# A change to a kernel

A Trainium2 kernel in raw Bass. Each change is traced through the code before it is run; then its result is given, and at the end why.

## The inputs

From the reference program:

~~~python
kernel_name = 'mk_vit_tower_d2_tok_img1024_r4_d8ce14'
~~~

The reference program's inputs, by name, type and shape:

~~~text
x: float32 [16, 3, 96, 96]
L0_tok_W_lin: float32 [256, 768]
L0_tok_b_lin: float32 [256]
L0_tok_class_token: float32 [1, 1, 256]
L0_tok_position_embeddings: float32 [1, 37, 256]
L0_attn_w_q: float32 [256, 1024]
L0_attn_w_k: float32 [256, 1024]
L0_attn_w_v: float32 [256, 1024]
L0_attn_w_o: float32 [1024, 256]
L0_attn_rel_bias_table: float32 [32, 16]
L0_ffn_router_w: float32 [7, 256]
L0_ffn_w_gate: float32 [7, 256, 1024]
L0_ffn_w_up: float32 [7, 256, 1024]
L0_ffn_w_down: float32 [7, 1024, 256]
L0_ffn_sw_gate: float32 [1, 256, 1024]
L0_ffn_sw_up: float32 [1, 256, 1024]
L0_ffn_sw_down: float32 [1, 1024, 256]
L1_attn_W_delta: float32 [256, 256]
L1_attn_b_delta: float32 [256]
L1_attn_W_value: float32 [256, 256]
L1_attn_b_value: float32 [256]
L1_ffn_W_r: float32 [256, 256]
L1_ffn_W_k: float32 [256, 256]
L1_ffn_W_v: float32 [256, 256]
L1_ffn_mu_r: float32 [256]
L1_ffn_mu_k: float32 [256]
~~~

## The kernel

This version passes the check below. Parts that the changes do not touch are left out, as marked.

~~~python
import math
from contextlib import ExitStack
import numpy as np
import concourse.bass as bass
from concourse import mybir
F32 = mybir.dt.float32
F32R = mybir.dt.float32r
ACT = mybir.ActivationFunctionType
ALU = mybir.AluOpType
AX = mybir.AxisListType
P = 128
B = 16
# ... lines 13 to 15 left out
T = NP + 1
N = B * T
D = 256
KD = D // P
FP = 3 * PATCH * PATCH
KF = FP // P
HEADS = 16
# ... lines 23 to 26 left out
REL = 2 * T - 1
MR = 48
# ... lines 29 to 33 left out
NC = N // C
BC = B // C
NPC = BC * NP
PAIRS = B // 2
# ... lines 38 to 71 left out
def pat(a, off, *dims):
    return bass.AP(a.tensor, a.offset + off, [list(a.ap[0])] + [list(d) for d in dims])
def vit_tower(nc, blocks, par, const, table, w_q, w_k, w_v, w_o, w_gate, w_up, w_down, w_l1, out):
    ctx = ExitStack()
    with ctx:
# ... lines 77 to 82 left out
        hT = sb("hT", KD * N)
# ... lines 84 to 97 left out
        ones = sb("ones_over_d", P)
        zero = sb("zeros", P)
        blank = sb("blank_rows", 2 * D)
        small = sb("small", 24)
# ... lines 102 to 107 left out
        brows = nc.dram_tensor("bias_rows", (HEADS, MR * REL), F32).ap()
# ... lines 109 to 158 left out
        XW = B * (T + 1)
# ... lines 160 to 170 left out
        r1 = L1W + 4 * KD * N
        assert rx + (E + 2) * R + TT * D <= r1 and E * N <= rx + E * R
        rcb = cb[:, CB_R:CB]
        comb, count = vreg[:, r1:r1 + 40], vreg[:, r1 + 40:r1 + 41]
        row_f, tok_w = vreg[:, r1 + 41:r1 + 51], vreg[:, r1 + 56:r1 + 66]
        L1AT = (HID // 2, HID + HID // 2, W1 + HID // 2, W1 + HID + HID // 2)
        def last_w(i, k, m):
            o = (L1AT[i] if i < 4 else 2 * W1 + KH // 2 * D) + k * D + m * P
            return ws[:, o:o + P]
        tmp = [vreg[:, o:o + KD * N] for o in [L1W + k * KD * N for k in range(4)] + [0, KD * N]]
        silu_k, prod_k = ptb[:, 2 * NC:4 * NC], sreg[:, 4 * G:4 * G + 2 * NC]
        silu_b, prod_b, wprod_b = (sreg[:, k * 2 * NC:(k + 1) * 2 * NC] for k in range(3))
        route = sreg[:, 4 * G + 2 * NC:3072]
        ex, sel = route[:, 0:35], route[:, 265:305]
        bias_t = ptb[0:HEADS, 0:REL]
        cbe = ptb[:, 0:N]
        ident = cb[:, CB_ID:CB_ID + P]
        XT = [(0, 4, 4, 0), (4, 8, 7, 0), (8, 10, 7, 0)]
        assert XT[-1][1] == TT * KD
        LG0, POS0, TOT0 = 0, 48, 88
        def route_bank(t):
            return 7 if t < TA else 6
        count_i = ctx.enter_context(nc.sbuf_tensor("count_i", [P, 1], mybir.dt.int32))
# ... lines 194 to 200 stand in the diff
            "d_zero d_rows d_x1 d_x2 xt_mm xt_ok sel_set pos_mm count_set rows_set acc_ok "
            "g_mm g_silu g_mul g_hi g_lo xg_mm g_xh g_xl g_y y_ok r_scaled mixed spread_mm hot_ok slot_ok yw_hi yw_lo merged "
            "b_mm b_silu b_mul b_hi b_lo b_dn "
            "rt_mm rt_shift rt_exp dve_chain comb_set cb_mm cb_ev "
            "up_lo dn0_hi dn0_lo gu_mm silu_ok gate_mul "
            "weighted cbe_set hid_hi hid_lo dn_mm moe_mm ra_mm ra_sig "
            "mix_mul mixr_mul mix_ok rk_mm r_sig k_relu k_sq vv_mm gated out_ok out0_ok").split()}
        d_patch = [sem(f"d_patch{i}") for i in range(KF)]
        d_late = [sem(f"d_late{i}") for i in range(C)]
        d_vm = [sem(f"d_vm{i}") for i in range(C)]
        d_w = [sem(f"d_w{i}") for i in range(3)]
        w_hi = [sem(f"w_hi{i}") for i in range(3)]
        w_lo = [sem(f"w_lo{i}") for i in range(3)]
        HALVES = ("g0", "u0", "g1", "u1")
        PARTS = HALVES + ("dn",)
        d_e = {n: sem(f"d_{n}") for n in PARTS}
        hi_e = {n: sem(f"hi_{n}") for n in PARTS}
        lo_e = {n: sem(f"lo_{n}") for n in PARTS}
        d_y = [sem(f"d_y{i}") for i in range(2)]
        d_back = [sem(f"d_back{t}") for t in range(TT)]
        def bank(k, cols=512, off=0):
            return ps[:, k, off:off + cols]
        def slot_rows(a, e, n=1):
# ... lines 224 to 256 left out
        def mean_bank(L, c):
            if L == 2:
                return bank(4 + 2 * c, NC)
            if (L, c) == (0, 1):
                return bank(7, NC)
            return bank(6, NC, P) if L == 1 and c == 1 else bank(2 * c, NC)
# ... lines 263 to 268 left out
        def rows_of(a, c, m):
            return a[:, m * N + c * NC:m * N + (c + 1) * NC]
        block = ctx.enter_context(nc.Block())
        @block.sync
        def _(sp):
            for k in range(KF):
                r = slice(k * FB, (k + 1) * FB)
                sp.dma_start(vreg[:, r], blocks[:, r]).then_inc(d_patch[k], 16)
            sp.dma_start(pb[:], par).then_inc(s["d_par"], 16)
            for i in range(C):
                r = slice(KF * FB + i * KF // C * NPC, KF * FB + (i + 1) * KF // C * NPC)
                sp.dma_start(vreg[:, r], blocks[:, r]).then_inc(d_late[i], 16)
            sp.dma_start(cb[:, 0:CB_ID], const[:, 0:CB_ID]).then_inc(s["d_bias_in"], 16)
            sp.dma_start(tb[0:BUCKETS, :], table).then_inc(s["d_bias_in"], 16)
            def gather_tokens(g, *pieces):
                at = 0
                for o, n in pieces:
                    sp.dma_start(pat(xv, 2 * KD * P * (g - 3) + at, [P, 2 * KD], [1, n]).bitcast(F32),
                                 pat(xs[:], o, [NT, 2 * KD], [1, n]).bitcast(F32)).then_inc(s["d_xv"], 16)
                    at += n
            def part(p):
                return ws[:, p * W1:(p + 1) * W1]
            def rows(w, k):
                return w.rearrange("(k p) n -> p k n", p=P)
            sp.dma_start(part(2).rearrange("p (k n) -> p k n", k=KD), rows(w_v, KD)).then_inc(d_w[2], 16)
            sp.dma_start(part(1).rearrange("p (k n) -> p k n", k=KD), rows(w_k, KD)).then_inc(d_w[1], 16)
            sp.dma_start(part(0).rearrange("p (k n) -> p k n", k=KD), rows(w_q, KD)).then_inc(d_w[0], 16)
# ... lines 296 to 303 stand in the diff
                             bass.AP(brows.tensor, brows.offset + T - 1, [[REL - 1, MR], [MR * REL, HEADS], [1, T]])
                             ).then_inc(s["d_bias"], 16)
            sp.wait_ge(w_lo[2], 1)
            sp.wait_ge(s["up_lo"], 1)
            sp.wait_ge(s["v_mm"], 1)
            sp.dma_start(part(2).rearrange("p (k n) -> p k n", k=HP), rows(w_o, HP)).then_inc(d_w[2], 16)
            def evicted(g):
                sp.wait_ge(s["v_ev_act"], g + 1)
                sp.wait_ge(s["v_ev_dve"], g + 1)
            def move(c, pair, to, rows):
                sp.dma_start(v_all[to:to + rows.shape[0], pair * INNER:(pair + 1) * INNER], rows).then_inc(d_vm[c], 16)
            def evicted_rows(g, r0, n):
                return v_rows_of(V_PAIR[g], r0, n) if V_PAIR[g] is not None else sq[r0:r0 + n, 0:INNER]
            def move_torn(g, i):
                r = torn(i)
                move(1, 6, r.start, evicted_rows(g, 3 * T, r.stop - r.start))
            evicted(0)
            move(0, 1, 0, evicted_rows(0, T, MR))
            evicted(1)
            move(0, 2, VR - MR, evicted_rows(1, T2 - MR, MR))
            sp.wait_ge(s["ln_lo"], 2)
            gather_tokens(3, (3 * T, 2 * T), (8 * T, T), (TORN * T + torn(2).start, T - torn(2).start))
            gather_tokens(4, (13 * T, 3 * T), (TORN * T + torn(1).start, GIVEN))
            sp.wait_ge(s["gap_set"], 4)
            evicted(2)
            move(1, 4, VR - MR, evicted_rows(2, T2 - MR, MR))
            move_torn(2, 0)
            evicted(3)
            move(0, 1, T2, evicted_rows(3, 0, MR))
            move(0, 2, 0, evicted_rows(3, T, MR))
            move(1, 4, 0, evicted_rows(3, T2, MR))
# ... lines 335 to 337 left out
            move(1, 6, VR - MR, evicted_rows(4, T2 - MR, MR))
# ... lines 339 to 359 left out
            sp.wait_ge(s["const_set"], 7)
# ... lines 361 to 410 left out
            def send(m0, m1, c):
                sp.dma_start(out.rearrange("(m p) n -> p m n", p=P)[:, m0:m1, c * NC:(c + 1) * NC],
                             chunk(tmp[5], c)[:, m0:m1, :]).then_inc(s["d_out"], 16)
# ... lines 414 to 421 left out
        def _(pool):
            g = nc.gpsimd
            g.memset(zero[:], 0.0).then_inc(s["const_set"], 1)
            g.memset(ones[:], 1.0 / D).then_inc(s["const_set"], 1)
            g.memset(eps[:], EPS).then_inc(s["const_set"], 1)
            for a in (xnf, xh, xl):
                g.memset(pat(a[:], N, [NT, KD], [1, NT - N]).bitcast(F32), 0.0).then_inc(s["const_set"], 1)
            g.memset(bias[0:QR, :], 0.0).then_inc(s["gap_set"], 1)
            g.memset(sreg[0:QR, 0:3 * SC], 0.0).then_inc(s["gap_set"], 1)
            g.memset(blank[0:SP, :], 0.0).then_inc(s["const_set"], 1)
            for pair in (PPC + 1, PPC + 2):
                g.memset(v_all[0:VR, pair * INNER:(pair + 1) * INNER], 0.0).then_inc(s["gap_set"], 1)
            def sum_tokens(L, c):
                pool.wait_ge(s["h_ready"], 4 * L + 2 * c + KD)
                g.tensor_tensor(rows_of(sq, c, 0), rows_of(hT, c, 0), rows_of(hT, c, 1), ALU.add).then_inc(s["stat_sum"], 1)
            def sum_squares(L, c):
                pool.wait_ge(s["ln_sq"], centred(L, c) + 1)
                g.tensor_tensor(rows_of(sq, c, 0), rows_of(sq, c, 0), rows_of(sq, c, 1), ALU.add).then_inc(s["stat_sum"], 1)
# ... lines 440 to 462 left out
            for t in range(2 * HP + 1):
# ... lines 464 to 468 left out
                if t >= 1:
# ... lines 470 to 472 left out
                    g.tensor_tensor(sc, sc, pat(stat[0:QR, :], (u % 3) * 24 + 16, [1, 8], [0, T]),
                                    ALU.mult).then_inc(s["normed"], 1)
# ... lines 475 to 518 left out
            with pool.Else():
                def dense_expert(e):
                    def weigh(u):
                        pool.wait_ge(s["gate_mul"], e * 16 + (u + 1 - BACK))
                        pool.wait_ge(s["hid_lo"], e * 16 + (u - 1 - BACK))
                        g.tensor_tensor(wprod_b[:, (u % 2) * NC:(u % 2 + 1) * NC],
                                        prod_b[:, (u % 2) * NC:(u % 2 + 1) * NC],
                                        cbe[:, (u // 8) * NC:(u // 8 + 1) * NC], ALU.mult).then_inc(s["weighted"], 1)
# ... lines 527 to 550 left out
                g.memset(small[:, 16:17], 0.0).then_inc(s["xg_mm"], E - 1)
# ... lines 552 to 555 left out
            for c in range(C):
                for m in range(KD):
                    pool.wait_ge(s["ln_xn"], 8 + 2 * c + m)
                    g.tensor_scalar(pat(tmp[4], m * N + c * NC, [T, BC], [1, T]),
                                    pat(xnf[:], m * XW + c * BC * (T + 1), [T + 1, BC], [1, T]),
                                    small[:, 4 + m:5 + m], None, ALU.mult).then_inc(s["mixr_mul"], 1)
            for i, (m, c) in enumerate(MC[:3]):
                r = slice(m * N + c * NC, m * N + (c + 1) * NC)
                pool.wait_ge(s["gated"], i + 1)
                g.tensor_tensor(tmp[5][:, r], hT[:, r], tmp[2][:, r], ALU.add).then_inc(s["out0_ok"], 1)
        @block.scalar
        def _(act):
# ... lines 568 to 578 left out
            for k in range(FULL, KF):
                act.wait_ge(d_patch[k], 16)
                a.activation(wh[:, k * D:(k + 1) * D], wlin_s(k), ACT.Copy).then_inc(s["tok_hi"], 1)
                a.activation(patch_h[:, patch_at(k, 0)], patch_s(k, 0), ACT.Copy).then_inc(s["tok_hi"], 1)
            for k in range(FULL, KF):
                act.wait_ge(d_late[k // (KF // C)], 16)
                a.activation(patch_h[:, patch_at(k, 1)], patch_s(k, 1), ACT.Copy).then_inc(s["tok_hi"], 1)
            def preload(func, j):
                a.activation(small[:, 8 + j:9 + j], eps[:, 0:1], func)
            def square(L, c):
                if (L, c) in FINE:
                    for m in range(KD):
                        act.wait_ge(s["ln_xc"], centred(L, c) + m + 1)
                        a.activation(rows_of(sq, c, m), rows_of(xc, c, m), ACT.Square).then_inc(s["ln_sq"], 1)
                else:
                    act.wait_ge(s["ln_xc"], centred(L, c) + 1)
                    a.activation(chunk(sq[:], c), chunk(xc[:], c), ACT.Square).then_inc(s["ln_sq"], 1)
# ... lines 596 to 607 left out
            act.wait_ge(s["const_set"], 6)
            square(0, 0)
# ... lines 610 to 614 left out
            act.wait_ge(s["tok_mm"], 4)
# ... lines 616 to 618 left out
            square(0, 1)
# ... lines 620 to 674 left out
            square(1, 0)
# ... lines 676 to 697 left out
            for u in range(FRONT):
                silu(0, u)
                if u == 0:
                    shared_high(0)
                    square(1, 1)
# ... lines 703 to 761 left out
            with act.If(act.value_load(count_i[0:1, 0:1]) <= HELD):
# ... lines 763 to 820 left out
                square(2, 0)
                back_high(3)
            with act.Else():
# ... lines 824 to 840 left out
                square(2, 0)
            def sigmoid_tables():
                a.preload_act_table_set("sigmoid_and_others")
            def delta(c, m):
# ... lines 845 to 847 left out
                a.activation(tmp[0][:, r], bank(4 + i, NC), ACT.Sigmoid,
                             bias=pb[:, PB_BD + m:PB_BD + m + 1]).then_inc(s["ra_sig"], 1)
                act.wait_ge(s["ra_sig"], 2 * i + 1)
                a.activation(tmp[2][:, r], tmp[0][:, r], ACT.Copy, scale=-1.0, bias=1.0).then_inc(s["ra_sig"], 1)
            def previous(c, m):
                act.wait_ge(s["ln_xn"], 8 + 2 * c + m)
                a.activation(pat(tmp[1], m * N + c * NC, [T, BC], [1, T]),
                             pat(xnf[:], m * XW + c * BC * (T + 1), [T + 1, BC], [1, T]),
                             ACT.Copy, scale=small[:, 6 + m:7 + m]).then_inc(s["mix_mul"], 1)
            def relu_first(c):
                act.wait_ge(s["rk_mm"], 4 * c + 2)
                a.activation(chunk(tmp[1], c), pat(bank(2 * c), 0, [512, KD], [1, NC]),
                             ACT.Relu).then_inc(s["k_relu"], 1)
            def receptance(c):
                for m in range(KD):
                    i = KD * c + m
                    act.wait_ge(s["rk_mm"], 4 * c + 3 + m)
                    a.activation(tmp[0][:, m * N + c * NC:m * N + (c + 1) * NC], bank(4 + i, NC),
                                 ACT.Sigmoid).then_inc(s["r_sig"], 1)
            log_exp_tables()
            root(2, 0)
            sigmoid_tables()
            delta(0, 0)
            square(2, 1)
            log_exp_tables()
            root(2, 1)
            sigmoid_tables()
# ... lines 875 to 882 stand in the diff
            previous(0, 1)
            root(3, 1)
            previous(1, 0)
            previous(1, 1)
            relu_first(0)
            sigmoid_tables()
            receptance(0)
            relu_first(1)
            receptance(1)
        @block.vector
        def _(dve):
            v = nc.vector
            chain = [0]
            def link(ins):
                chain[0] += 1
                ins.then_inc(s["dve_chain"], 1)
                dve.wait_ge(s["dve_chain"], chain[0])
            def sub(o, x, hi):
                return v.tensor_tensor(o, x, hi.bitcast(F32), ALU.subtract)
            def columns_low(p, h, ready):
                dve.wait_ge(w_hi[p], ready)
                sub(columns(wl, p, h), columns(ws, p, h), columns(wh, p, h)).then_inc(w_lo[p], 1)
            def patch_low(k, c, split):
                dve.wait_ge(s["tok_hi"], split)
                sub(patch_l[:, patch_at(k, c)], patch_s(k, c), patch_h[:, patch_at(k, c)]).then_inc(s["tok_lo"], 1)
            SPLIT0 = 2 * (KF - FULL)
            for k in range(FULL, KF):
                r = slice(k * D, (k + 1) * D)
                dve.wait_ge(s["tok_hi"], 2 * (k - FULL) + 1)
                sub(wl[:, r], wlin_s(k), wh[:, r]).then_inc(s["tok_lo"], 1)
                patch_low(k, 0, 2 * (k - FULL) + 2)
            dve.wait_ge(s["d_par"], 16)
# ... lines 915 to 921 stand in the diff
                v.scalar_tensor_tensor(out=pat(hT[:], m * N + c * NC + 1, [T, BC], [1, NP]),
                                       in0=bank(4 + i, NPC).rearrange("p (b n) -> p b n", b=BC),
                                       scalar=pb[:, PB_BLIN + m:PB_BLIN + m + 1],
                                       in1=pat(pb[:], PB_POS + m * T + 1, [0, BC], [1, NP]),
                                       op0=ALU.add, op1=ALU.add).then_inc(s["h_ready"], 1)
            def centre(L, c):
                dve.wait_ge(s["ln_mean"], 2 * L + c + 1)
                if (L, c) in FINE:
                    for m in range(KD):
                        v.tensor_tensor(rows_of(xc, c, m), rows_of(hT, c, m), mean_bank(L, c),
                                        ALU.subtract).then_inc(s["ln_xc"], 1)
                else:
                    v.tensor_tensor(chunk(xc[:], c), chunk(hT[:], c), pat(mean_bank(L, c), 0, [0, KD], [1, NC]),
                                    ALU.subtract).then_inc(s["ln_xc"], 1)
            def normal(L, c):
                dve.wait_ge(s["ln_rs"], 2 * L + c + 1)
                if (L, c) in FINE:
                    for m in range(KD):
                        v.tensor_tensor(xnf[:, m * NT + c * NC:m * NT + (c + 1) * NC], rows_of(xc, c, m),
                                        rstd[:, c * NC:(c + 1) * NC], ALU.mult).then_inc(s["ln_xn"], 1)
                else:
                    v.tensor_tensor(chunk(xnf[:], c, NT), chunk(xc[:], c), pat(rstd[:], c * NC, [0, KD], [1, NC]),
                                    ALU.mult).then_inc(s["ln_xn"], 1)
# ... lines 945 to 948 left out
                dve.wait_ge(s["v_mm"], 2 * g + 2)
                v.tensor_copy(v_half(g, 1), ps[0:V_ROWS[g], v_bank(g, 1), :]).then_inc(s["v_ev_dve"], 1)
            embedded(0)
            embedded(1)
            patch_low(FULL, 1, SPLIT0 + 1)
            patch_low(FULL + 1, 1, SPLIT0 + 2)
            centre(0, 0)
            patch_low(FULL + 2, 1, SPLIT0 + 3)
            patch_low(FULL + 3, 1, SPLIT0 + 4)
            columns_low(2, 1, 1)
            dve.wait_ge(s["bias_mm"], 1)
            v.tensor_copy(bias_t, bank(5, REL)[0:HEADS, :]).then_inc(s["bias_ev"], 1)
            normal(0, 0)
            embedded(2)
            embedded(3)
            low(0, 0)
            columns_low(1, 0, 1)
            centre(0, 1)
            columns_low(0, 0, 1)
            v_evac(0)
            normal(0, 1)
            v_evac(1)
            low(0, 1)
# ... lines 972 to 978 stand in the diff
                    hp = t // 2
                    dve.wait_ge(s["sc_mm"], t + 1)
                    if t >= 3:
                        dve.wait_ge(s["pt_mm"], t - 2)
                    v.tensor_tensor(pat(sreg[0:QR, :], (t % 3) * SC, [4 * T2, 2], [T2, 4], [1, T]),
                                    pat(ps[0:QR, 0, :], 0, [512, 2], [T, 4], [1, T]),
                                    pat(bias[0:QR, :], 2 * hp * T, [T, 2], [0, 4], [1, T]),
                                    ALU.add).then_inc(s["sc_ev"], 1)
                    dve.wait_ge(s["sc_ev"], t + 1)
                    v.tensor_reduce(stat[0:QR, (t % 3) * 24:(t % 3) * 24 + 8], tiles8(t),
                                    AX.X, ALU.max).then_inc(s["maxed"], 1)
                if t >= 3:
                    u = t - 3
                    hp, c = u // 2, u % 2
                    dve.wait_ge(s["ctx_hi"], u + 1)
                    sub(context_of(ctx_l, hp, c), context_banks(), context_of(ctx_h, hp, c)).then_inc(s["ctx_lo"], 1)
                if 1 <= t <= 2 * HP:
                    u = t - 1
                    sm, rc = (stat[0:QR, (u % 3) * 24 + 8 * k:(u % 3) * 24 + 8 * k + 8] for k in (1, 2))
                    dve.wait_ge(s["expd"], u + 1)
                    v.tensor_reduce(sm, tiles8(u), AX.X, ALU.add).then_inc(s["summed"], 1)
                    dve.wait_ge(s["summed"], u + 1)
                    v.reciprocal(rc, sm).then_inc(s["recip"], 1)
# ... lines 1002 to 1009 left out
            def add_attention(i):
# ... lines 1011 to 1013 left out
                v.tensor_tensor(hT[:, r], hT[:, r], bank(6 - 2 * c + m, NC), ALU.add).then_inc(s["h_ready"], 1)
# ... lines 1015 to 1039 left out
            def rank_experts(t0, t1):
# ... lines 1041 to 1046 left out
                link(v.tensor_tensor(pat(eq, 0, *three), pat(eq, 0, *three),
                                     pat(cb[:], CB_TRI, [0, n], [E, E], [1, E]), ALU.mult))
                link(v.tensor_tensor(gt[:, 0:n * 49], gt[:, 0:n * 49], eq[:, 0:n * 49], ALU.add))
                link(v.tensor_reduce(rank[:, r], pat(gt, 0, [E, n * E], [1, E]), AX.X, ALU.add))
                link(v.tensor_scalar(selm[:, r], rank[:, r], 1.5, None, ALU.is_lt))
                v.tensor_tensor(pat(sel, t0 * 8, [8, n], [1, E]), pat(selm, t0 * E, [E, n], [1, E]),
                                pat(rcb, RB_REAL + t0, [1, n], [0, E]), ALU.mult).then_inc(s["sel_set"], 1)
# ... lines 1054 to 1057 left out
            def token_weights():
                dve.wait_ge(s["rt_exp"], 1)
                link(v.tensor_tensor(ex, ex, selm, ALU.mult))
                link(v.tensor_reduce(sm5, pat(ex, 0, [E, TT], [1, E]), AX.X, ALU.add))
                link(v.reciprocal(sm5, sm5))
                v.memset(pat(comb, E, [8, TT]), 1.0).then_inc(s["comb_set"], 1)
                v.tensor_tensor(pat(comb, 0, [8, TT], [1, E]), pat(ex, 0, [E, TT], [1, E]),
                                pat(sm5, 0, [1, TT], [0, E]), ALU.mult).then_inc(s["comb_set"], 1)
            def rows(i, t0, t1):
# ... lines 1067 to 1072 left out
                link(v.tensor_tensor_scan(first, rcb[:, RB_KEEP:RB_SLOT], tot, 0.0, ALU.mult, ALU.add))
                link(v.tensor_tensor(pat(rowb, t0 * E, [E, n], [1, E]),
                                     pat(bank(route_bank(t0)), POS0 + t0 * 8, [8, n], [1, E]),
                                     pat(first, t0, [1, n], [TT + 1, E]), ALU.add))
                for k in range(2):
                    w = v.scalar_tensor_tensor(out=pick[:, k * 35 + t0 * E:k * 35 + t1 * E], in0=rank[:, r],
                                               scalar=float(k), in1=rowb[:, r], op0=ALU.is_equal, op1=ALU.mult)
                link(w)
                for k in range(2):
                    w = v.tensor_reduce(row_f[:, k * TT + t0:k * TT + t1],
                                        pat(pick, k * 35 + t0 * E, [E, n], [1, E]), AX.X, ALU.add)
# ... lines 1084 to 1090 left out
            def late_rows():
                link(v.tensor_scalar(place, pat(rowb, E - 1, [E, TT]), 1.0 / EP, 1.0 - (E - 1) / EP, ALU.mult, ALU.add))
                link(v.tensor_tensor(place, place, pat(selm, E - 1, [E, TT]), ALU.mult))
                link(v.tensor_scalar(place, place, -1.0, None, ALU.add))
            def choice_weights():
                for k in range(2):
                    w = v.scalar_tensor_tensor(out=pat(pick, k * 35, [E, TT], [1, E]), in0=pat(rank, 0, [E, TT], [1, E]),
                                               scalar=float(k), in1=pat(comb, 0, [8, TT], [1, E]),
                                               op0=ALU.is_equal, op1=ALU.mult)
                link(w)
                v.tensor_reduce(tok_w, pat(pick, 0, [E, 2 * TT], [1, E]), AX.X, ALU.add)
            def add_shared(i, done):
                m, c = MC[i]
                r = slice(m * N + c * NC, m * N + (c + 1) * NC)
                v.tensor_tensor(hT[:, r], hT[:, r], bank(4 + i, NC), ALU.add).then_inc(done, 1)
# ... lines 1106 to 1108 left out
            for u in range(FRONT):
# ... lines 1110 to 1114 left out
                v.tensor_tensor(prod_b[:, r], silu_b[:, r], bank(2 * (u % 2) + 1, NC),
                                ALU.mult).then_inc(s["gate_mul"], 1)
# ... lines 1117 to 1151 left out
            def back_mul(i):
# ... lines 1153 to 1157 left out
                v.tensor_tensor(prod_k[:, r], silu_k[:, r], bank(2 * (i % 2) + 1, NC), ALU.mult).then_inc(s["b_mul"], 1)
# ... lines 1159 to 1162 left out
            def weigh(t):
# ... lines 1164 to 1166 left out
                v.scalar_tensor_tensor(out=back0[0:n, o:o + D], in0=back0[0:n, o:o + D],
                                       scalar=tok_w[0:n, t:t + 1], in1=back1[0:n, o:o + D],
                                       op0=ALU.mult, op1=ALU.add).then_inc(s["mixed"], 1)
# ... lines 1170 to 1176 left out
            def dense_expert(e):
                for u in range(16):
# ... lines 1179 to 1181 left out
                    v.tensor_tensor(prod_b[:, r], silu_b[:, r], bank(2 * (u % 2) + 1, NC),
                                    ALU.mult).then_inc(s["gate_mul"], 1)
            link(v.tensor_scalar(small[:, 4:8], pb[:, PB_MUR:PB_MUR + 4], -1.0, 1.0, ALU.mult, ALU.add))
            linked = chain[0]
            with dve.If(dve.value_load(count_i[0:1, 0:1]) <= HELD):
# ... lines 1187 to 1193 left out
                def spread_weights():
                    dve.wait_ge(s["spread_mm"], 2)
                    dve.wait_ge(s["hot_ok"], 1)
                    for st in range(ST):
                        for b, at, c, n0, n1 in SPREAD:
                            w = v.tensor_tensor(sq[:, st * N + c * NC + n0:st * N + c * NC + n1],
                                                hot(st, c, n0, n1).bitcast(F32), bank(b, n1 - n0, at), ALU.mult)
                    w.then_inc(s["slot_ok"], 1)
                    dve.wait_ge(s["slot_ok"], 1)
                def gathered_expert(e):
                    x, final = e - 1, e == E
                    def gate(i):
                        dve.wait_ge(s["g_silu"], x * 4 + (i + 1))
                        v.tensor_tensor(pat(prod_g, (i % 2) * G, [SLOTS, 2], [1, SLOTS]),
                                        pat(silu_g, (i % 2) * G, [SLOTS, 2], [1, SLOTS]),
                                        pat(bank(2 * (i % 2)), SLOTS, [512, 2], [1, SLOTS]),
                                        ALU.mult).then_inc(s["g_mul"], 1)
# ... lines 1211 to 1231 left out
                    if final:
                        v.tensor_reduce(slot_w, pat(sq[:], 0, [N, ST], [1, N]), AX.X, ALU.add).then_inc(s["slot_ok"], 1)
# ... lines 1234 to 1238 left out
                    if final:
                        dve.wait_ge(s["slot_ok"], 2)
                        for st in range(ST):
                            dve.wait_ge(s["yw_hi"], st + 1)
                            r = slice(st * D, (st + 1) * D)
                            v.scalar_tensor_tensor(out=yw_l[0:SP, r], in0=bank(4 + st, D)[0:SP, :],
                                                   scalar=slot_w[0:SP, st:st + 1],
                                                   in1=yw_h[0:SP, r].bitcast(F32), op0=ALU.mult,
# ... lines 1247 to 1263 left out
                def add_merged(m, c):
                    r = slice(m * N + c * NC, m * N + (c + 1) * NC)
                    v.tensor_tensor(hT[:, r], hT[:, r], bank(4 + 2 * c + m, NC), ALU.add).then_inc(s["h_ready"], 1)
# ... lines 1267 to 1285 left out
            with dve.Else():
# ... lines 1287 to 1306 left out
                piece_low("g0", NX)
                dve.wait_ge(s["moe_mm"], KD)
                add_shared(0, s["h_ready"])
                add_shared(1, s["h_ready"])
                back()
                centre(2, 0)
                normal(2, 0)
                dve.wait_ge(s["b_dn"], BACK + 1)
                add_shared(2, s["h_ready"])
                add_shared(3, s["h_ready"])
            def mark(ins):
                chain[0] += 1
                ins.then_inc(s["dve_chain"], 1)
                return chain[0]
            def inject(c, m):
                i = KD * c + m
                r = slice(m * N + c * NC, m * N + (c + 1) * NC)
                dve.wait_ge(s["ra_sig"], 2 * i + 2)
                v.memset(pat(tmp[2], m * N + c * NC, [T, BC]), 0.0)
                dve.wait_ge(s["ra_mm"], 2 * i + 2)
                return mark(v.scalar_tensor_tensor(out=tmp[1][:, r], in0=bank(i, NC),
                                                   scalar=pb[:, PB_BV + m:PB_BV + m + 1],
                                                   in1=tmp[0][:, r], op0=ALU.add, op1=ALU.mult))
            def state(c, m, injected):
# ... lines 1331 to 1336 stand in the diff
                v.tensor_tensor(hT[:, r], hT[:, r], tmp[3][:, r], ALU.add).then_inc(s["h_ready"], 1)
            def normal_spread(c):
                dve.wait_ge(s["ln_rs"], 7 + c)
                for m in range(KD):
                    v.tensor_tensor(pat(xnf[:], m * XW + c * BC * (T + 1) + 1, [T + 1, BC], [1, T]),
                                    pat(xc[:], m * N + c * NC, [T, BC], [1, T]),
                                    pat(rstd[:], c * NC, [T, BC], [1, T]), ALU.mult).then_inc(s["ln_xn"], 1)
            def mix(c, k, m):
                j = 2 * k + m
                dve.wait_ge(s["ln_xn"], 8 + 2 * c + m)
                dve.wait_ge(s["mix_mul"] if k else s["mixr_mul"], 2 * c + m + 1)
                v.scalar_tensor_tensor(out=pat(tmp[2 + k], m * N + c * NC, [T, BC], [1, T]),
                                       in0=pat(xnf[:], m * XW + c * BC * (T + 1) + 1, [T + 1, BC], [1, T]),
                                       scalar=pb[:, PB_MUR + j:PB_MUR + j + 1],
                                       in1=pat(tmp[(4, 1)[k]], m * N + c * NC, [T, BC], [1, T]),
                                       op0=ALU.mult, op1=ALU.add).then_inc(s["mix_ok"], 1)
            def relu_square(c):
                dve.wait_ge(s["k_relu"], c + 1)
                dve.wait_ge(s["mix_ok"], 4 * c + 4)
                v.tensor_tensor(chunk(tmp[4], c), chunk(tmp[1], c), chunk(tmp[1], c), ALU.mult).then_inc(s["k_sq"], 1)
# ... lines 1357 to 1365 stand in the diff
            v.memset(pat(xnf[:], 0, [T + 1, KD * B]), 0.0)
            add_state(1, 1, scan11)
            normal_spread(0)
            centre(3, 1)
            mix(0, 1, 0)
            mix(0, 0, 0)
            mix(0, 1, 1)
            mix(0, 0, 1)
            normal_spread(1)
            mix(1, 1, 0)
            mix(1, 1, 1)
            mix(1, 0, 0)
            mix(1, 0, 1)
            relu_square(0)
            relu_square(1)
            for i, (m, c) in enumerate(MC):
                r = slice(m * N + c * NC, m * N + (c + 1) * NC)
                dve.wait_ge(s["r_sig"], i + 1)
                dve.wait_ge(s["vv_mm"], i + 1)
                w = v.tensor_tensor(tmp[2][:, r], tmp[0][:, r], bank(i, NC), ALU.mult)
                if i < 3:
                    w.then_inc(s["gated"], 1)
                else:
                    link(w)
                    v.tensor_tensor(tmp[5][:, r], hT[:, r], tmp[2][:, r], ALU.add).then_inc(s["out_ok"], 1)
        @block.tensor
        def _(pe):
            mm = nc.tensor.matmul
            def three(o, a_h, a_l, b_h, b_l, start, stop):
                mm(o, a_h, b_h, start=start, stop=False)
                mm(o, a_h, b_l, start=False, stop=False)
                return mm(o, a_l, b_h, start=False, stop=stop)
            def keep_clock(n, b=3):
                for _ in range(n):
                    mm(bank(b, P), zero[:], zero[:], start=True, stop=True)
            pe.wait_ge(s["const_set"], 1)
            keep_clock(9)
            def mean(L, c):
                if (L, c) in SUM_MEAN:
                    pe.wait_ge(s["stat_sum"], SUM_MEAN.index((L, c)) + 1)
                    mm(mean_bank(L, c), ones[:], rows_of(sq, c, 0), start=True, stop=True).then_inc(s["ln_mean"], 1)
                    return
                for k in range(KD):
                    pe.wait_ge(s["h_ready"], 4 * L + 2 * c + (k + 1 if (L, c) in FINE else KD))
# ... lines 1410 to 1415 stand in the diff
                    mm(var_bank(L, c), ones[:], rows_of(sq, c, 0), start=True, stop=True).then_inc(s["ln_var"], 1)
                    return
                for k in range(KD):
                    pe.wait_ge(s["ln_sq"], centred(L, c) + (k if (L, c) in FINE else 0) + 1)
                    w = mm(var_bank(L, c), ones[:], sq[:, k * N + c * NC:k * N + (c + 1) * NC],
                           start=(k == 0), stop=(k == KD - 1))
                w.then_inc(s["ln_var"], 1)
            def embed(k, c):
                for m in range(KD):
                    o = bank(4 + KD * c + m, NPC)
                    if k < FULL:
                        mm(o, wlin_s(k)[:, m * P:(m + 1) * P], patch_s(k, c), start=(k == 0), stop=False)
                    else:
                        w_ = slice(k * D + m * P, k * D + (m + 1) * P)
                        w = three(o, wh[:, w_], wl[:, w_], patch_h[:, patch_at(k, c)], patch_l[:, patch_at(k, c)],
                                  False, k == KF - 1)
                        if k == KF - 1:
                            w.then_inc(s["tok_mm"], 1)
            for k in range(KF):
                if k < FULL:
                    pe.wait_ge(d_patch[k], 16)
                else:
                    pe.wait_ge(s["tok_lo"], 2 * (k - FULL) + 2)
                embed(k, 0)
# ... lines 1440 to 1446 stand in the diff
                pe.wait_ge(s["tok_lo"], 2 * (KF - FULL) + k - FULL + 1)
                embed(k, 1)
                if k == FULL:
                    variance(0, 0)
                    pe.wait_ge(s["d_bias_in"], 32)
                    mm(ps[0:HEADS, 5, 0:REL], tb[0:BUCKETS, :], cb[0:BUCKETS, CB_OH:CB_OH + REL],
                       start=True, stop=True).then_inc(s["bias_mm"], 1)
            def value_full(g, n):
                for k in range(KD):
                    o = k * NT + V_FIRST[g] * T
                    w = mm(ps[0:V_ROWS[g], v_bank(g, n), :], xnf[:, o:o + V_ROWS[g]],
                           ws[:, 2 * W1 + k * INNER + n * 512:2 * W1 + k * INNER + (n + 1) * 512],
                           start=(k == 0), stop=(k == KD - 1))
                w.then_inc(s["v_mm"], 1)
            def value(g, n):
                if g >= 2:
                    pe.wait_ge(s["v_ev_act"] if n == 0 else s["v_ev_dve"], g)
                for k in range(KD):
                    x_h, x_l = v_tokens(g, k)
                    w_ = slice(2 * W1 + k * INNER + n * 512, 2 * W1 + k * INNER + (n + 1) * 512)
                    w = three(ps[0:V_ROWS[g], v_bank(g, n), :], x_h, x_l, wh[:, w_], wl[:, w_], k == 0, k == KD - 1)
                w.then_inc(s["v_mm"], 1)
            pe.wait_ge(d_w[2], 16)
            pe.wait_ge(s["ln_xn"], 1)
            value_full(0, 0)
            mean(0, 1)
# ... lines 1473 to 1479 left out
            pe.wait_ge(s["bias_ev"], 1)
# ... lines 1481 to 1509 left out
            for t in range(2 * HP + 2):
                if t < 2 * HP:
# ... lines 1512 to 1516 left out
                    for jb in range(4):
                        for a_, hd in ((0, 0), (0, 1), (1, 0), (1, 1)):
                            i = image(half, jb // 2, jb % 2, a_)
                            r = slice(64 * hd, 64 * hd + 64)
                            w = mm(ps[RT * a_:RT * a_ + T, hd, jb * T:(jb + 1) * T],
# ... lines 1522 to 1538 left out
                if t + 2 < 2 * HP:
# ... lines 1540 to 1544 left out
                    if t == 0:
                        for g in (2, 3):
                            if g == 3:
                                pe.wait_ge(s["d_xv"], 80)
# ... lines 1549 to 1556 left out
                if t >= 2:
# ... lines 1558 to 1563 left out
                    for j, a_ in ((0, 0), (0, 1), (1, 0), (1, 1)):
                        vo = (4 * half + 2 * j + a_) * INNER + hp * P
                        for b, hd in ((0, 0), (0, 1), (1, 0), (1, 1)):
                            po = (u % 2) * NC + (2 * hd + j) * T2 + a_ * T
                            k_ = slice(RT * b, RT * b + T + b * (T2 - RT))
                            w = mm(ps[64 * hd:64 * hd + 64, 4 + b, (2 * j + a_) * T:(2 * j + a_ + 1) * T],
# ... lines 1570 to 1577 left out
            mean(1, 0)
# ... lines 1579 to 1604 left out
            def logits(t0, t1, normed):
                pe.wait_ge(s["ln_xn"], normed)
                for t in range(t0, t1):
                    for k in range(KD):
                        w = mm(bank(route_bank(t), E, LG0 + t * 8), xnf[:, k * NT + t * P:k * NT + (t + 1) * P],
# ... lines 1610 to 1622 left out
            def positions(t0, t1, chosen):
                pe.wait_ge(s["sel_set"], chosen)
                b, r = route_bank(t0), slice(t0 * 8, t1 * 8)
                for o, c_ in ((POS0, RB_TRI), (TOT0, RB_ONES)):
                    w = mm(bank(b, (t1 - t0) * 8, o + t0 * 8), rcb[:, c_:c_ + P], sel[:, r], start=True, stop=True)
# ... lines 1628 to 1649 left out
            mean(1, 1)
# ... lines 1651 to 1716 left out
            def full(o, w_i, m, x, o0, width, ready=None):
                for k in range(KD):
                    if ready:
                        pe.wait_ge(s["ln_xn"], ready + k)
                    w = mm(o, last_w(w_i, k, m), x[:, k * width + o0:k * width + o0 + NC],
                           start=(k == 0), stop=(k == KD - 1))
                return w
            def gate(c, w_i, m):
                i = KD * c + m
                if c == 0:
                    pe.wait_ge(s["ln_xn"], 5)
                full(bank(i + 4 * (w_i == 0), NC), w_i, m, xnf, c * NC, NT, ready=6 if c else None).then_inc(s["ra_mm"], 1)
            def project(c, w_i, x, mixed):
                pe.wait_ge(s["mix_ok"], mixed)
                for m in range(KD):
                    b = KD * c + m + (4 if w_i == 2 else 0)
                    full(bank(b, NC), w_i, m, x, c * NC, N).then_inc(s["rk_mm"], 1)
            def values(c):
                pe.wait_ge(s["k_sq"], c + 1)
                for m in range(KD):
                    full(bank(KD * c + m, NC), 4, m, tmp[4], c * NC, N).then_inc(s["vv_mm"], 1)
            def last_layer():
                pe.wait_ge(s["b_mul"], BACK)
                pe.wait_ge(s["d_l1"], 32)
                gate(0, 0, 0)
                mean(2, 1)
                gate(0, 1, 0)
# ... lines 1744 to 1753 stand in the diff
                keep_clock(8, 1)
                variance(3, 1)
                project(0, 3, tmp[3], 3)
                project(0, 2, tmp[2], 4)
                project(1, 3, tmp[3], 6)
                values(0)
                project(1, 2, tmp[2], 8)
                values(1)
            pe.wait_ge(s["count_set"], 1)
            with pe.If(pe.value_load(count_i[0:1, 0:1]) <= HELD):
                def spread(a, first, step):
                    for t in range(TT):
                        n = tokens(t)
                        w = nc.tensor.transpose(bank(4 + t // 4, n, (t % 4) * P),
                                                pat(a[0:n, :], first + t * step, [0, P]), ident[0:n, 0:n])
                    w.then_inc(s["spread_mm"], 1)
                def merge(c, between=lambda: None):
                    pe.wait_ge(s["yw_lo"], ST)
                    pe.wait_ge(s["mixed"], TT if c else 3)
                    for m in range(KD):
                        if m == 1:
                            between()
                        o = 4 + 2 * c + m
                        for st in range(ST):
                            y_ = slice(st * D + m * P, st * D + (m + 1) * P)
                            mm(bank(o, NC), yw_h[0:SP, y_], hot(st, c)[0:SP, :], start=(c == 0 and st == 0), stop=False)
                            mm(bank(o, NC), yw_l[0:SP, y_], hot(st, c)[0:SP, :], start=False, stop=False)
                        t, k0, k1, at = PART[c]
                        mm(bank(o, k1 - k0, at), back0[:, t * D + m * P:t * D + (m + 1) * P], ident[:, k0:k1],
                           start=False, stop=False)
                    for m in range(KD):
                        for i, (t, at) in enumerate(WHOLE[c]):
                            n = tokens(t)
                            w = mm(bank(4 + 2 * c + m, n, at), back0[0:n, t * D + m * P:t * D + (m + 1) * P],
# ... lines 1788 to 1855 left out
                mean(2, 0)
# ... lines 1857 to 1861 left out
            with pe.Else():
# ... lines 1863 to 1866 left out
                for i in range(KD):
                    mm(bank(4 + i, NC), zero[:], xnf[:, 0:NC], start=True, stop=False)
                for e in range(E):
                    if e >= 2:
                        pe.wait_ge(s["cb_ev"], 2 * (e - 1))
                    for t in range(TT):
                        w = mm(ps[:, 2 * (e % 2) + t // 4, (t % 4) * P:(t % 4 + 1) * P],
# ... lines 1874 to 1878 left out
                for i in range(KD):
                    mm(bank(4 + i, P), zero[:], ident, start=False, stop=True).then_inc(s["moe_mm"], 1)
# ... lines 1881 to 1883 left out
                mean(2, 0)
                variance(2, 0)
                last_layer()
def bucket_onehot():
# ... lines 1888 to 1894 left out
    for j in range(REL):
# ... lines 1896 to 1906 left out
def kernel(**inputs):
# ... lines 1908 to 1912 left out
    im = x["x"].reshape(B, 3, GRID, PATCH, GRID, PATCH).transpose(1, 3, 5, 0, 2, 4).reshape(FP, B * NP)
# ... lines 1914 to 1941 left out
    return np.ascontiguousarray(r.results[0]["out_h"].reshape(D, B, T).transpose(1, 2, 0))
~~~

## The check

Each version is built for the chip and then run in the instruction-level simulator with its race detector on. The run must end, and the outputs must be finite and agree with the reference within bounds. A version can fail by a data race, a semaphore race, a deadlock, NaN or inf, wrong values, a read of memory that it has not written, or a refusal by the build. The simulator fills memory that was never written with NaN and refuses most reads of bytes that still belong to an earlier tile.

## Change 1, to the kernel above

~~~diff
--- before.py
+++ after.py
@@ -194,7 +194,7 @@
         row_i = ctx.enter_context(nc.sbuf_tensor("row_i", [P, 2 * TT], mybir.dt.uint32))
         s = {n: sem(n) for n in (
             "d_par d_bias_in d_const d_l1 d_out "
-            "const_set stat_sum gap_set d_xv bias_mm bias_ev d_brows d_bias tok_hi tok_lo tok_mm cls_set h_ready "
+            "const_set stat_sum gap_set d_xv bias_mm bias_ev scanned d_bias tok_hi tok_lo tok_mm old_mean h_ready "
             "ln_mean ln_xc ln_sq ln_var ln_log ln_rs ln_xn ln_hi ln_lo "
             "v_mm v_ev_act v_ev_dve q_mm k_mm q_ev k_ev sc_mm sc_ev maxed shifted expd summed recip normed "
             "pt_mm pt_ev ctx_mm ctx_hi ctx_lo wo_mm "
@@ -296,8 +296,8 @@
             sp.dma_start(cb[:, CB_ID:CB], const[:, CB_ID:CB]).then_inc(s["d_const"], 16)
             sp.wait_ge(s["bias_ev"], 1)
             sp.dma_start(brows.rearrange("h (q r) -> h q r", r=REL),
-                         pat(bias_t, 0, [0, MR], [1, REL])).then_inc(s["d_brows"], 16)
-            sp.wait_ge(s["d_brows"], 16)
+                         pat(bias_t, 0, [0, MR], [1, REL])).then_inc(s["d_bias"], 16)
+            sp.wait_ge(s["d_bias"], 16)
             sp.wait_ge(s["gap_set"], 1)
             for b2 in range(2):
                 sp.dma_start(bias[b2 * RT:b2 * RT + MR, :].rearrange("q (h k) -> q h k", k=T),
@@ -875,8 +875,8 @@
             delta(0, 1)
             delta(1, 0)
             delta(1, 1)
+            square(3, 0)
             log_exp_tables()
-            square(3, 0)
             root(3, 0)
             previous(0, 0)
             square(3, 1)
@@ -915,7 +915,7 @@
             link(v.tensor_tensor(small[:, 0:KD], pb[:, PB_CLS:PB_CLS + KD],
                                  pat(pb[:], PB_POS, [T, KD]), ALU.add))
             v.tensor_copy(pat(hT[:], 0, [N, KD], [T, B]),
-                          pat(small[:], 0, [1, KD], [0, B])).then_inc(s["cls_set"], 1)
+                          pat(small[:], 0, [1, KD], [0, B]))
             def embedded(i):
                 m, c = MC[i]
                 dve.wait_ge(s["tok_mm"], i + 1)
@@ -972,7 +972,7 @@
             dve.wait_ge(s["d_const"], 16)
             v.memset(sel, 0.0).then_inc(s["sel_set"], 1)
             dve.wait_ge(s["sel_set"], 1)
-            dve.wait_ge(s["d_bias"], 32)
+            dve.wait_ge(s["d_bias"], 48)
             dve.wait_ge(s["gap_set"], 2)
             for t in range(2 * HP + 3):
                 if t < 2 * HP:
@@ -1331,6 +1331,14 @@
                 r = slice(m * N + c * NC, m * N + (c + 1) * NC)
                 dve.wait_ge(s["dve_chain"], injected)
                 return mark(v.tensor_tensor_scan(tmp[3][:, r], tmp[2][:, r], tmp[1][:, r], 0.0, ALU.mult, ALU.add))
+            def last_state(injected):
+                r = slice(N, N + NC)
+                dve.wait_ge(s["dve_chain"], injected)
+                v.tensor_tensor_scan(tmp[3][:, r], tmp[2][:, r], tmp[1][:, r], 0.0, ALU.mult, ALU.add
+                                     ).then_inc(s["scanned"], 1)
+                dve.wait_ge(s["scanned"], 1)
+                dve.wait_ge(s["old_mean"], 1)
+                v.tensor_tensor(hT[:, r], hT[:, r], tmp[3][:, r], ALU.add).then_inc(s["h_ready"], 1)
             def add_state(c, m, scanned):
                 r = slice(m * N + c * NC, m * N + (c + 1) * NC)
                 dve.wait_ge(s["dve_chain"], scanned)
@@ -1357,9 +1365,10 @@
             centre(2, 1)
             add_state(0, 0, state(0, 0, inject(0, 0)))
             normal(2, 1)
-            add_state(0, 1, state(0, 1, inject(0, 1)))
-            scan10 = state(1, 0, inject(1, 0))
+            last_state(inject(0, 1))
+            in10 = inject(1, 0)
             centre(3, 0)
+            scan10 = state(1, 0, in10)
             in11 = inject(1, 1)
             add_state(1, 0, scan10)
             scan11 = state(1, 1, in11)
@@ -1410,6 +1419,13 @@
                     w = mm(mean_bank(L, c), ones[:], hT[:, k * N + c * NC:k * N + (c + 1) * NC],
                            start=(k == 0), stop=(k == KD - 1))
                 w.then_inc(s["ln_mean"], 1)
+            def old_mean():
+                pe.wait_ge(s["h_ready"], 13)
+                mm(mean_bank(3, 0), ones[:], rows_of(hT, 0, 0), start=True, stop=False)
+                mm(mean_bank(3, 0), ones[:], rows_of(hT, 0, 1), start=False, stop=False).then_inc(s["old_mean"], 1)
+            def state_mean():
+                pe.wait_ge(s["scanned"], 1)
+                mm(mean_bank(3, 0), ones[:], rows_of(tmp[3], 0, 1), start=False, stop=True).then_inc(s["ln_mean"], 1)
             def variance(L, c):
                 if (L, c) in SUM_VAR:
                     pe.wait_ge(s["stat_sum"], len(SUM_MEAN) + SUM_VAR.index((L, c)) + 1)
@@ -1440,7 +1456,6 @@
             pe.wait_ge(d_late[0], 16)
             embed(0, 1)
             pe.wait_ge(s["const_set"], 3)
-            pe.wait_ge(s["cls_set"], 1)
             mean(0, 0)
             embed(1, 1)
             for k in range(FULL, KF):
@@ -1744,10 +1759,11 @@
                 variance(2, 1)
                 gate(0, 0, 1)
                 gate(0, 1, 1)
+                old_mean()
                 gate(1, 0, 0)
                 gate(1, 1, 0)
                 gate(1, 0, 1)
-                mean(3, 0)
+                state_mean()
                 gate(1, 1, 1)
                 variance(3, 0)
                 mean(3, 1)
~~~

### Trace

1. The diff in order.
- Semaphores: `d_brows` and `cls_set` go, `scanned` and `old_mean` come.
- SP: the `brows` store and its wait use `d_bias`.
- ACT: `square(3, 0)` moves ahead of `log_exp_tables()`.
- DVE: the class-token copy into `hT` loses its increment, and the bias wait goes from 32 to 48.
- DVE: new `last_state` handles c=0, m=1 on `tmp[3]` and `hT`, with `scanned`, `old_mean`, `h_ready`.
- DVE: `centre(3, 0)` now stands between `inject(1, 0)` and its scan.
- PE: new `old_mean` and `state_mean` write `mean_bank(3, 0)`. The `cls_set` wait goes, and `mean(3, 0)` becomes the pair.

2. Is `d_bias` ambiguous? The `brows` store adds 16. SP waits `d_bias` 16 before it issues the two `bias` loads, so only the store can meet that wait. The loads, b2=0 and 1, bring the total to 48, and DVE waits for 48, the full sum. The Trainium skill's DMA page warns of partial counts when DMAs share a semaphore; here the first is complete before the others start, and the last wait takes everything. The count closes. No printed line other than these raises `d_bias` or waits on it.

3. Does PE see the class tokens? The copy writes `hT` elements m*N + b*T, while `embedded(i)` starts at +1, so they are disjoint. `mean(0, 0)` waits for `h_ready` from `embedded`, later on the same in-order DVE queue. If `(0, 0)` goes through `stat_sum`, `sum_tokens` waits `h_ready` 2. A later increment covering an earlier unmarked write is also how `v.memset(pat(xnf[:], ...))` reaches ACT through `ln_xn`. `centre(0, 0)` follows `ln_mean`, which follows `h_ready`. Nothing is lost with `cls_set`.

4. Does the ACT move deadlock? `square(3, 0)` needs `ln_xc` from `centre(3, 0)`, which needs `ln_mean` 7 from `state_mean`. PE reaches that after `gate(1, 0, 1)`, without anything from ACT after `delta(1, 1)`. `delta(1, 1)` uses only gates issued before `state_mean`. Only a table load changed place relative to the square, and no wait changed order. The queue progresses.

5. PE counts. `h_ready` is 12 after layer 2 in both branches, and `add_state(0, 0, ...)` makes 13. `old_mean()` waits 13, so it reads the updated `hT` (0,0) and the old `hT` (0,1). DVE adds the state to (0,1) only after `dve.wait_ge(s["old_mean"], 1)`, so that write-after-read is ordered.

6. Bank 0. `mean_bank(3, 0)` is `bank(0, NC)`. `gate(0, 1, 0)` wrote bank 0 earlier and `inject(0, 0)` read it; `state(0, 0, ...)` waited on that inject before `h_ready` could reach 13. While the group is open PE runs `gate(1, 0, 0)` into bank 6, `gate(1, 1, 0)` into bank 2 and `gate(1, 0, 1)` into bank 7. No start touches bank 0, so its written bits remain set. The third matmul adds `ones` times `tmp[3]` (0,1). The sum is the mean of h00 new + h01 old + state01, which is correct. `rows_of(tmp[3], 0, 1)` is N..N+NC, the range `last_state` scans. `tmp[3]` already serves as a moving operand in `project`.

7. Deadlock around `last_state`. `inject(0, 1)` needs `ra_sig` 4 and `ra_mm` 4, meaning gates up to `gate(0, 1, 1)`, all before `old_mean()`. `old_mean` needs 13, given earlier by DVE. `inject(1, 0)` needs `ra_sig` 6 and `ra_mm` 6, meaning `gate(1, 0, 0)` and `gate(1, 1, 0)`, both before `state_mean`. `centre(3, 0)` needs `state_mean`, whose `scanned` has already been issued. `in11` needs `gate(1, 1, 1)`, after `state_mean`. There is no cycle.

8. Is `tmp[3]` (0,1) overwritten while PE reads it? The next writer is `mix(0, 1, 1)`, behind `normal_spread(0)`, `ln_rs` 7, and the variance of `(3, 0)`, which follows `centre(3, 0)` and `ln_mean` 7. That is ordered.

9. Now the read of `hT` in `centre(3, 0)`. It waits `ln_mean` >= 2*3+0+1 = 7, then reads rows (0,0) and (0,1), in either the FINE or the chunk form. Who orders the (0,1) read behind `last_state`'s `v.tensor_tensor(hT[:, r], hT[:, r], tmp[3][:, r], ALU.add)`? Before the change `mean(3, 0)` waited `h_ready` 14, the increment of that add, so `ln_mean` 7 carried it back to DVE. Now `ln_mean` 7 comes from `state_mean()`, which waits only `scanned` 1. `scanned` is raised by the scan, before the add. The add's `h_ready` 14 is no longer behind `ln_mean` 7.

10. Could another wait carry it? DVE between add and centre runs `inject(1, 0)`: waits `ra_sig` 6, memset, wait `ra_mm` 6, a `scalar_tensor_tensor` with `mark`. `ra_mm` 6 comes from PE after `old_mean()` (`h_ready` 13) and `ln_xn` 6, both earlier than the add. `ra_sig` follows the same gates. The mark's `dve_chain` value is waited only in `state(1, 0, in10)`, which the diff moved after `centre(3, 0)`. In the old order that wait stood before the centre and would also have covered the add. Both covers have gone together.

11. Does queue order suffice on DVE? The Trainium skill's VectorE page says the drain does not make a same-engine read-after-write safe without a semaphore. It also reports that one intervening DVE op removed the stale read in measurements, and two ops stand between here. So silicon values could come out right, but that is a timing observation, not an ordering. The kernel treats such pairs as needing a wait: `state(1, 0, in10)` still waits on `in10` with the centre in between, and `last_state` waits on its own `scanned`. The suspicion stands: write and read of `hT` columns N..N+NC are unordered.

12. Remaining places. `add_state(1, 0, scan10)` and `scan11` wait on their marks. `centre(3, 1)` follows `mean(3, 1)` with `h_ready` 16, and the counts 15 and 16 are kept. `centre(3, 0)` does not touch the operands of the delayed scan.

13. Weighing. Counts, bank 0, the mean arithmetic and the queues hold. The one fault found is the read of `hT` (0,1) by `centre(3, 0)` after the add in `last_state`, with no semaphore in either branch or any schedule. The race detector should report it; the reservation is that it may accept same-engine order past intervening operations. The forecast is a data race.

Verdict before the run: it fails with a data race (chance of passing: 20 in 100).

### Result

The version failed with a data race.

~~~text
RaceCondition: Single-core race (core 0)
READ(hT) without proper synchronization with prior op WRITE(hT) which is DVE instruction #335, but this READ is only synchronized with DVE instructions through #334.
Prior Instruction I-2703 : DVE TensorTensor wait:S[old_mean]>=1 out=[dt.float32@hT_set+592:[[1184, 128], [1, 296]]] in=[dt.float32@hT_set+592:[[1184, 128], [1, 296]], dt.float32@v_region_set+6704:[[8192, 128], [1, 296]]] op=AluOpType.add  update:S[h_ready]++1
Current Instruction I-2710 : DVE TensorTensor out=[dt.float32@x_centred_set+592:[[1184, 128], [1, 296]]] in=[dt.float32@hT_set+592:[[1184, 128], [1, 296]], dt.float32@ps_set:[[4096, 128], [1, 296]]] op=AluOpType.subtract  update:S[ln_xc]++1
~~~

## Trying a fix

Step 9 found this fault. I-2703, waiting on `old_mean`, is the add in `last_state`; it raises `h_ready` to 14. I-2710 is the m=1 subtract of `centre(3, 0)`, reading `hT` at +592. The add is #335, the read's cover #334. DVE needs `h_ready` 14 first.

~~~diff
--- before.py
+++ after.py
@@ -1368,4 +1368,5 @@
             last_state(inject(0, 1))
             in10 = inject(1, 0)
+            dve.wait_ge(s["h_ready"], 14)
             centre(3, 0)
             scan10 = state(1, 0, in10)
~~~

The wait takes the add's own increment, the fourteenth of `h_ready`, so both reads of `centre(3, 0)` follow the write. The add was issued earlier on DVE, so no new cycle arises, and the increments to 15 and 16 come after the wait. `old_mean`, `state_mean` and the delayed scan stay. The remaining risk is a later fault that this race hid, for instance around `tmp[3]` or bank 0; the recount found none, so a pass is likely. Chance of passing: 91 in 100.

The patched version passed the check.

The run confirms that the wait lets the check pass; the patched version was not run on a chip. It cures the fault, since the wait counts the add's own increment. Standing before `centre(3, 0)`, it also holds back the m=0 subtract, which does not read the range the add writes. The early mean and the delayed scan stay. No other place to mend shows in the printed code.

## Why change 1 failed

The checker decides the case: a DVE read of bytes that an earlier DVE instruction wrote needs a wait that covers that write, or an explicit drain between the two. Before the change, the `h_ready` wait in `mean(3, 0)` protected these lines through `ln_mean`. The VectorE page of the Trainium skill measured that one intervening DVE op removes a stale read. Three intervene here, so stale data on a chip looks unlikely but is not ruled out.

The trace in hindsight. Step 9 decided it, and step 10 excluded the other covers. The subtract that the message shows covers one m, so `(3, 0)` takes the FINE form that step 9 left open. Three DVE ops therefore stand between the add and the reported read, one more than step 11 counts. The message also settles step 13's reservation: intervening operations did not satisfy the checker. Step 4 on `delta(1, 1)` and step 5 on 12 "in both branches" rested partly on left-out lines. With the missing wait supplied, the patched version passed, which agrees with the other places that step 13 held to be sound.

To carry over. When a statistic is computed from parts so that its signal no longer waits for an in-place update, check whether a later reader of the updated buffer relied on that signal, and whether a moved same-engine wait had been covering it as well.
